# A change to a kernel

A Trainium2 kernel in Tile for eight cores. Each change is traced through the code before it is run; then its result is given, and at the end why.

## The inputs

From the reference program:

~~~python
kernel_name = 'mk_macaron_d1_jaxref_r8_874586'
~~~

The reference program's inputs, by name, type and shape, before any split over the cores:

~~~text
L0_attn_x: bfloat16 [1, 2048, 128]
L0_attn_w_kv_down: bfloat16 [128, 128]
L0_attn_w_kv_up: bfloat16 [128, 2048]
L0_attn_w_q: bfloat16 [128, 1024]
L0_attn_w_out: bfloat16 [1024, 128]
L0_ffn_rW: bfloat16 [128, 8]
L0_ffn_rb: bfloat16 [8]
L0_ffn_W1: bfloat16 [8, 128, 512]
L0_ffn_b1: bfloat16 [8, 512]
L0_ffn_W2: bfloat16 [8, 512, 128]
L0_ffn_b2: bfloat16 [8, 128]
L0_ffn_sW1: bfloat16 [2, 128, 512]
L0_ffn_sb1: bfloat16 [2, 512]
L0_ffn_sW2: bfloat16 [2, 512, 128]
L0_ffn_sb2: bfloat16 [2, 128]
~~~

## The kernel

This version passes the check below.

~~~python
import concourse.bass as bass
import concourse.tile as tile
from concourse import mybir
F32 = mybir.dt.float32
F16 = mybir.dt.float16
BF16 = mybir.dt.bfloat16
U32 = mybir.dt.uint32
I32 = mybir.dt.int32
ALU = mybir.AluOpType
ACT = mybir.ActivationFunctionType
AX = mybir.AxisListType
GROUPS = [list(range(8))]
LMIN, LMAX = 1e-35, 1e30
PAIRS = [(8, 9), (0, 1), (2, 3), (4, 5), (6, 7)]
def input_shard_spec():
    return {}
def kernel(tc, ins, outs):
    nc = tc.nc
    x_in = ins["L0_attn_x"]
    out = outs[0]
    cst = tc.alloc_tile_pool(name="cst", bufs=1)
    wrk = tc.alloc_tile_pool(name="wrk", bufs=2)
    big = tc.alloc_tile_pool(name="big", bufs=2, space=bass.MemoryType.PSUM)
    acc = tc.alloc_tile_pool(name="acc", bufs=4, space=bass.MemoryType.PSUM)
    def B(shape=(128, 1024), dt=F32):
        return big.tile(list(shape), dt, tag="b", name="b")
    def A(shape, dt=F32):
        return acc.tile(list(shape), dt, tag="a", name="a")
    sched = tc.manual_schedule(engines={mybir.EngineType.PE, mybir.EngineType.Activation, mybir.EngineType.DVE})
    sched.__enter__()
    ones32 = cst.tile([128, 128], F32, name="ones32")
    nc.gpsimd.memset(ones32[:], 1.0)
    id32 = cst.tile([128, 128], F32, name="id32")
    nc.gpsimd.affine_select(
        out=id32[:], in_=ones32[:], pattern=[[-1, 128]], compare_op=ALU.is_equal, fill=0.0, base=0, channel_multiplier=1
    )
    dm = cst.tile([128, 128], BF16, name="dm")
    nc.gpsimd.affine_select(
        out=dm[:], in_=id32[:], pattern=[[0, 128]], compare_op=ALU.not_equal, fill=-1.0, base=-127, channel_multiplier=1
    )
    nc.gpsimd.memset(dm[:, 127:128], 0.0)
    idp32 = cst.tile([128, 128], F32, name="idp32")
    nc.gpsimd.affine_select(
        out=idp32[:], in_=ones32[:], pattern=[[-1, 8], [-8, 16]], compare_op=ALU.is_equal, fill=0.0, base=0, channel_multiplier=1
    )
    iota = cst.tile([128, 8], F32, name="iota")
    nc.gpsimd.iota(iota[:], pattern=[[1, 8]], base=0, channel_multiplier=0, allow_small_or_imprecise_dtypes=True)
    pid = nc.sync.partition_id()
    x = cst.tile([128, 2, 128], BF16, name="x")
    xv = x_in.rearrange("o (h p r) c -> (o r) p h c", h=2, r=8, p=128)
    nc.sync.dma_start(out=x[:], in_=xv[bass.ds(pid, 1)].rearrange("o p h c -> (o p) h c"))
    W1 = cst.tile([128, 10, 512], BF16, name="W1")
    W1p = cst.tile([128, 10, 512], BF16, name="W1p")
    W2 = cst.tile([128, 10, 4, 128], BF16, name="W2")
    rW = cst.tile([128, 8], BF16, name="rW")
    rb = cst.tile([1, 8], BF16, name="rb")
    rWp = cst.tile([128, 8], F16, name="rWp")
    b2 = cst.tile([10, 128], BF16, name="b2")
    nc.scalar.dma_start(out=W1[:, 8:10, :], in_=ins["L0_ffn_sW1"].rearrange("e c h -> c e h"))
    nc.scalar.dma_start(out=rW[:], in_=ins["L0_ffn_rW"][:, :])
    nc.scalar.dma_start(out=rb[:], in_=ins["L0_ffn_rb"].rearrange("(o e) -> o e", o=1))
    def load1(p):
        a = PAIRS[p][0]
        nc.sync.dma_start(out=W1[:, a : a + 2, :], in_=ins["L0_ffn_W1"][a : a + 2].rearrange("e c h -> c e h"))
    def load2(p):
        a = PAIRS[p][0]
        w2 = ins["L0_ffn_W2"][a : a + 2] if a < 8 else ins["L0_ffn_sW2"]
        nc.sync.dma_start(out=W2[:, a : a + 2], in_=w2.rearrange("e (p k) d -> p e k d", k=4))
    for f, p in [(load1, 1), (load1, 2), (load2, 0), (load2, 1), (load1, 3), (load2, 2), (load1, 4), (load2, 3), (load2, 4)]:
        f(p)
    nc.gpsimd.dma_start(out=W1p[127:128, 8:10, :], in_=ins["L0_ffn_sb1"].rearrange("(o e) h -> o e h", o=1))
    nc.gpsimd.dma_start(out=W1p[127:128, 0:8, :], in_=ins["L0_ffn_b1"].rearrange("(o e) h -> o e h", o=1))
    nc.gpsimd.dma_start(out=b2[0:8, :], in_=ins["L0_ffn_b2"][:, :])
    nc.gpsimd.dma_start(out=b2[8:10, :], in_=ins["L0_ffn_sb2"][:, :])
    wd = cst.tile([128, 128], BF16, name="wd")
    nc.sync.dma_start(out=wd[:], in_=ins["L0_attn_w_kv_down"][:, :])
    wkv = cst.tile([128, 2, 128], BF16, name="wkv")
    for k in range(2):
        nc.sync.dma_start(out=wkv[:, k, :], in_=ins["L0_attn_w_kv_up"][:, bass.ds(pid * 128 + k * 1024, 128)])
    wq = cst.tile([128, 128], BF16, name="wq")
    nc.sync.dma_start(out=wq[:], in_=ins["L0_attn_w_q"][:, bass.ds(pid * 128, 128)])
    wo = cst.tile([128, 8, 128], BF16, name="wo")
    nc.sync.dma_start(out=wo[:], in_=ins["L0_attn_w_out"].rearrange("(r f) d -> f r d", f=128))
    warm = cst.tile([128, 512], BF16, name="warm")
    nc.vector.memset(warm[:], 0.0)
    tiny = cst.tile([1, 8], F32, name="tiny")
    nc.vector.memset(tiny[:], 0.0)
    nc.scalar.activation(tiny[:], tiny[:], ACT.Gelu)
    half = cst.tile([128, 2], F32, name="half")
    nc.vector.memset(half[:], -0.5)
    e127 = cst.tile([1, 128], BF16, name="e127")
    nc.vector.memset(e127[:], 0.0)
    nc.vector.memset(e127[:, 127:128], 1.0)
    def dummy(n):
        wp = A([128, 512])
        for i in range(n):
            nc.tensor.matmul(wp[:], lhsT=warm[:, 0:128], rhs=warm[:], start=True, stop=True)
    dummy(8)
    id16 = cst.tile([128, 128], F16, name="id16")
    nc.vector.tensor_copy(id16[:], id32[:])
    idb = cst.tile([128, 128], BF16, name="idb")
    nc.vector.tensor_copy(idb[:], id32[:])
    def fold(e, act):
        ps = A([128, 512])
        nc.tensor.matmul(ps[:], lhsT=dm[:], rhs=W1[:, e, :], start=True, stop=True)
        if act:
            nc.scalar.copy(W1p[0:127, e, :], ps[0:127, :])
        else:
            nc.vector.tensor_copy(W1p[0:127, e, :], ps[0:127, :])
    class St:
        pass
    def ln_new(n, nm):
        s = St()
        s.n, s.nm = n, nm
        s.st = wrk.tile([128, n, 6], F32, name="st" + nm)
        s.mv = wrk.tile([128, n, 2], F32, name="mv" + nm)
        s.rs = wrk.tile([128, n], F32, name="rs" + nm)
        s.xn = wrk.tile([128, n, 128], F16, name="xn" + nm)
        return s
    def ln1(s, src):
        s.src = src
        for t in range(s.n):
            nc.vector.bn_stats(s.st[:, t, :], src[t])
        for t in range(s.n):
            nc.vector.bn_aggr(s.mv[:, t, :], s.st[:, t, :])
        nc.vector.tensor_scalar(s.rs[:], s.mv[:, :, 1], 1e-5, None, ALU.add)
        s.pow = nc.gpsimd.tensor_tensor(s.rs[:], s.rs[:], half[:, 0 : s.n], op=ALU.pow)
    def ln2(s):
        for t in range(s.n):
            nc.vector.tensor_scalar(
                s.xn[:, t, :], s.src[t], s.mv[:, t, 0:1], s.rs[:, t : t + 1], ALU.subtract, ALU.mult
            )
    def ffn_new(n, nm):
        s = ln_new(n, nm)
        s.xT = wrk.tile([128, n, 128], F16, name="xT" + nm)
        s.wT = wrk.tile([10, n, 128], BF16, name="wT" + nm)
        s.w = wrk.tile([128, n, 8], F32, name="w" + nm)
        nc.vector.memset(s.xT[:], 1.0)
        nc.vector.memset(s.wT[:], 1.0)
        return s
    def ln3(s, pool=None):
        tp = (pool or A)([128, s.n, 128], F16)
        for t in range(s.n):
            nc.tensor.transpose(tp[:, t, :], s.xn[:, t, :], id16[:])
        nc.vector.tensor_copy(s.xT[0:127], tp[0:127])
    def route1(s):
        route1a(s)
        route1b(s)
    def route1a(s):
        n, nm = s.n, s.nm
        gp = A([128, n, 8])
        for t in range(n):
            nc.tensor.matmul(gp[:, t, :], lhsT=s.xT[:, t, :], rhs=rWp[:], start=True, stop=True)
        s.gp = gp
    def route1b(s):
        n, nm, gp = s.n, s.nm, s.gp
        g = wrk.tile([128, n, 8], F32, name="g" + nm)
        nc.vector.tensor_copy(g[:], gp[:])
        m8 = wrk.tile([128, n, 8], F32, name="m8" + nm)
        ix = wrk.tile([128, n, 8], U32, name="ix" + nm)
        s.ixf = wrk.tile([128, n, 2], F32, name="ixf" + nm)
        s.d = wrk.tile([128, n], F32, name="d" + nm)
        for t in range(n):
            nc.vector.max(out=m8[:, t, :], in_=g[:, t, :])
        nc.vector.tensor_tensor(s.d[:], m8[:, :, 0], m8[:, :, 1], op=ALU.subtract)
        for t in range(n):
            nc.vector.max_index(out=ix[:, t, :], in_max=m8[:, t, :], in_values=g[:, t, :])
        nc.vector.tensor_copy(s.ixf[:], ix[:, :, 0:2])
    def route2(s):
        nc.scalar.activation(s.d[:], s.d[:], ACT.Tanh, scale=0.5)
    def route3(s):
        n, nm = s.n, s.nm
        pp = wrk.tile([128, 2, n], F32, name="pp" + nm)
        w2 = wrk.tile([128, n, 8], F32, name="w2" + nm)
        nc.vector.tensor_scalar(pp[:, 0, :], s.d[:], 0.25, 0.25, ALU.mult, ALU.add)
        nc.vector.tensor_scalar(pp[:, 1, :], s.d[:], -0.25, 0.25, ALU.mult, ALU.add)
        for t in range(n):
            nc.vector.tensor_scalar(s.w[:, t, :], iota[:], s.ixf[:, t, 0:1], pp[:, 0, t : t + 1], ALU.is_equal, ALU.mult)
            nc.vector.tensor_scalar(w2[:, t, :], iota[:], s.ixf[:, t, 1:2], pp[:, 1, t : t + 1], ALU.is_equal, ALU.mult)
        nc.vector.tensor_tensor(s.w[:], s.w[:], w2[:], op=ALU.add)
    def route4(s):
        tw = A([8, s.n, 128])
        for t in range(s.n):
            nc.tensor.transpose(tw[:, t, :], s.w[:, t, :], id32[:])
        nc.vector.tensor_scalar(s.wT[0:8], tw[:], 4.0, None, ALU.mult)
    def unit_h(s, t, pair, apart=False):
        hp = None if apart else B((128, 2, 4, 128))
        ht = wrk.tile([128, 2, 4, 128], BF16, name="ht", tag="ht", bufs=6)
        for j, e in enumerate(pair):
            h = A([128, 4, 128])[:] if apart else hp[:, j]
            for k in range(4):
                nc.tensor.matmul(
                    h[:, k, :],
                    lhsT=W1p[:, e, :].rearrange("c (p k) -> c k p", k=4)[:, k, :],
                    rhs=s.xT[:, t, :],
                    start=True,
                    stop=True,
                )
            if apart:
                nc.scalar.activation(ht[:, j], h, ACT.Gelu)
        if not apart:
            nc.scalar.activation(ht[:], hp[:], ACT.Gelu)
        return ht
    def unit_y(s, t, pair, ht, res, final=None, first=0, res2=None):
        shared = pair[0] >= 8
        y = A([128, 2, 128])
        for j, e in enumerate(pair):
            o = 0 if shared else j
            for k in range(4):
                nc.tensor.matmul(
                    y[:, o, :],
                    lhsT=ht[:, j, k, :],
                    rhs=W2[:, e, k, :],
                    start=(k == 0 and (j == 0 or not shared)),
                    stop=(k == 3 and not shared),
                )
        if shared:
            nc.tensor.matmul(y[:, 0, :], lhsT=s.wT[:, t, :], rhs=b2[:], start=False, stop=True)
        def add(which=(0, 1)):
            if shared:
                nc.vector.scalar_tensor_tensor(
                    res, y[:, 0, :], 0.25, s.src[t] if pair == PAIRS[first] else res, op0=ALU.mult, op1=ALU.add
                )
            else:
                for j in (which,) if isinstance(which, int) else which:
                    e = pair[j]
                    if res2 is not None and j == 1:
                        if e == 1:
                            nc.vector.tensor_scalar(res2, y[:, 1, :], s.w[:, t, 1:2], None, ALU.mult)
                        else:
                            nc.vector.scalar_tensor_tensor(
                                res2, y[:, 1, :], s.w[:, t, e : e + 1], res2, op0=ALU.mult, op1=ALU.add
                            )
                        if e == 7:
                            nc.vector.tensor_tensor(res if final is None else final, res, res2, op=ALU.add)
                        continue
                    dst = final if (final is not None and e == 7) else res
                    add = s.src[t] if e == PAIRS[first][0] else res
                    nc.vector.scalar_tensor_tensor(
                        dst, y[:, j, :], s.w[:, t, e : e + 1], add, op0=ALU.mult, op1=ALU.add
                    )
        return add
    x1 = cst.tile([128, 2, 128], F32, name="x1")
    xb = cst.tile([128, 2, 128], F32, name="xb")
    xs = cst.tile([128, 2, 128], F16, name="xs")
    xg = [cst.tile([128, 8, 128], F16, name=f"xg{h}") for h in range(2)]
    s1 = ffn_new(2, "1")
    fold(8, 1)
    fold(9, 1)
    ps = A([128, 8])
    nc.tensor.matmul(ps[:], lhsT=dm[:], rhs=rW[:], start=True, stop=False)
    nc.tensor.matmul(ps[:], lhsT=e127[:], rhs=rb[:], start=False, stop=True)
    fold(0, 1)
    fold(1, 1)
    ln1(s1, [x[:, 0, :], x[:, 1, :]])
    nc.vector.tensor_copy(rWp[:], ps[:])
    ln2(s1)
    ln3(s1)
    fold(2, 0)
    fold(3, 1)
    qz = [cst.tile([128, 2048], F16, name=f"qz{h}") for h in range(2)]
    kz = [cst.tile([128, 2048], F16, name=f"kz{h}") for h in range(2)]
    va = cst.tile([128, 16, 2, 65], BF16, name="va")
    onA = cst.tile([128, 128], BF16, name="onA")
    one1 = cst.tile([128, 128], BF16, name="one1")
    onB = cst.tile([128, 128], BF16, name="onB")
    cm = cst.tile([128, 2, 32], F16, name="cm")
    offs = cst.tile([128, 2], F32, name="offs")
    kl = cst.tile([128, 2, 32], F16, name="kl")
    with tc.issue_after(s1.pow.ins):
        for a, lo in ((0, 64), (1, 0)):
            nc.gpsimd.memset(kz[a][lo : lo + 64, :].bitcast(U32), 0)
            nc.gpsimd.memset(kz[a][lo : lo + 1, :].bitcast(U32), 0x3C003C00)
            nc.gpsimd.memset(qz[a][lo : lo + 64, :].bitcast(U32), 0)
        nc.gpsimd.memset(onA[:], 1.0 / 256.0)
        nc.gpsimd.memset(one1[:], 1.0)
        nc.gpsimd.memset(onB[:], 0.0)
        nc.gpsimd.memset(onB[0:32, :], 1.0 / 64.0)
        nc.gpsimd.memset(offs[:, 0:1], -8.0 * 28.0)
        nc.gpsimd.memset(offs[:, 1:2], 0.0)
        nc.gpsimd.memset(kl[:], 0.0)
        nc.gpsimd.memset(cm[:], 0.0)
        nc.gpsimd.affine_select(
            out=cm[:],
            in_=cm[:],
            pattern=[[0, 2], [-1, 32]],
            compare_op=ALU.is_ge,
            fill=-60000.0,
            base=0,
            channel_multiplier=1,
        )
        nc.gpsimd.memset(va[:, :, :, 64:65], 1.0)
    units = [(0, 0), (1, 0), (0, 1), (1, 1), (0, 2), (1, 2), (0, 3), (0, 4), (1, 3), (1, 4)]
    hts = {}
    def H1(t, p):
        hts[t, p] = unit_h(s1, t, PAIRS[p])
    def ym(t, p):
        return unit_y(s1, t, PAIRS[p], hts[t, p], x1[:, t, :], first=1 - t, res2=xb[:, t, :])
    def Y1(t, p):
        ym(t, p)()
    sa = [ln_new(1, f"a{h}") for h in range(2)]
    ROW = (64, 0)
    def gather2(h, norm=True):
        if norm:
            ln2(sa[h])
        tp = A([128, 128], F16)
        nc.tensor.transpose(tp[:], sa[h].xn[:, 0, :], id16[:])
        nc.vector.tensor_copy(xs[:, h, :], tp[:])
        with tc.collective(replica_groups=GROUPS, shared_outs=[xg[h][:]], sems=1) as cc:
            cc.remote_dma_broadcast_einops(xg[h][:], xs[:, h, :], remote_sem=cc.sems[0], repeat="R p f -> S p R f")
            cc.wait_inc(cc.sems[0], 16, acquire=[xg[h][:]])
    sh = {}
    def shift1():
        sp = A([128, 2, 128])
        nc.tensor.matmul(sp[:, 0, 0:32], lhsT=wkv16[:, 0, :], rhs=xs[:, 0, 0:32], start=True, stop=True)
        nc.tensor.matmul(sp[:, 1, :], lhsT=wq16[:], rhs=xs[:, 0, :], start=True, stop=True)
        sh["ql"] = ql = wrk.tile([128, 128], F16, name="ql")
        nc.vector.tensor_copy(kl[0:64, 0, :], sp[0:64, 0, 0:32])
        nc.vector.tensor_copy(kl[64:128, 1, :], sp[64:128, 0, 0:32])
        nc.vector.tensor_copy(ql[:], sp[:, 1, :])
    def shift2():
        klf = kl[:].rearrange("p a k -> p (a k)")
        sp = A([128, 2, 2, 32])
        nc.tensor.matmul(sp[:, 0], lhsT=sh["ql"][:], rhs=klf, start=True, stop=True)
        nc.tensor.matmul(sp[:, 1], lhsT=sh["ql"][:], rhs=klf, start=True, stop=False)
        nc.tensor.matmul(sp[:, 1], lhsT=id16[:], rhs=cm[:].rearrange("p a k -> p (a k)"), start=False, stop=True)
        rmx = wrk.tile([128, 2, 2], F32, name="rmx")
        nc.vector.tensor_reduce(rmx[:], sp[:], axis=AX.X, op=ALU.max)
        sm = wrk.tile([128, 2], BF16, name="sm")
        with nc.allow_low_precision(reason="the shift cancels in the softmax"):
            nc.vector.tensor_reduce(sm[:], rmx[:], axis=AX.X, op=ALU.add)
        sh["sm"] = sm
    def shift2b():
        sm = sh["sm"]
        cp = A([128, 2])
        nc.tensor.matmul(cp[:, 0:1], lhsT=onA[:], rhs=sm[:, 0:1], start=True, stop=True)
        nc.tensor.matmul(cp[:, 1:2], lhsT=onB[:], rhs=sm[:, 1:2], start=True, stop=True)
        cv = wrk.tile([128, 2], F32, name="cv")
        nc.vector.tensor_tensor(cv[:], offs[:], cp[:], op=ALU.subtract)
        for lo, hi, col in ((32, 512, 0), (0, 32, 1)):
            for a in range(2):
                r = ROW[a]
                nc.vector.tensor_scalar(
                    qz[a][r : r + 1, lo:hi], kz[a][r : r + 1, lo:hi], cv[r : r + 1, col : col + 1], None, ALU.mult
                )
        sh["cv"] = cv
    def shift3(j, heads=(0, 1), eng=nc.gpsimd):
        for a in heads:
            r = ROW[a]
            c = slice(j * 512, j * 512 + 512)
            last = eng.tensor_scalar(qz[a][r : r + 1, c], kz[a][r : r + 1, c], sh["cv"][r : r + 1, 0:1], None, ALU.mult)
        return last
    idp = cst.tile([128, 128], BF16, name="idp")
    nc.gpsimd.tensor_copy(idp[:], idp32[:])
    wq16 = cst.tile([128, 128], F16, name="wq16")
    wdT = cst.tile([128, 128], BF16, name="wdT")
    wkv16 = cst.tile([128, 2, 128], F16, name="wkv16")
    H1(0, 0)
    route1(s1)
    route2(s1)
    H1(1, 0)
    fold(4, 0)
    route3(s1)
    H1(0, 1)
    fold(5, 0)
    H1(0, 2)
    fold(6, 0)
    fold(7, 1)
    y01 = ym(0, 1)
    H1(0, 3)
    H1(0, 4)
    route4(s1)
    y01()
    Y1(0, 2)
    Y1(0, 0)
    Y1(0, 3)
    Y1(0, 4)
    ln1(sa[0], [x1[:, 0, :]])
    ps = A([128, 128], BF16)
    nc.tensor.transpose(ps[:], wd[:], idb[:])
    nc.scalar.copy(wq16[:], wq[:])
    nc.scalar.copy(wdT[:], ps[:])
    H1(1, 1)
    ps = A([128, 256])
    nc.tensor.matmul(ps[:], lhsT=wdT[:], rhs=wkv[:], start=True, stop=True)
    nc.scalar.copy(wkv16[:], ps[:])
    H1(1, 2)
    y10 = ym(1, 0)
    y11 = ym(1, 1)
    H1(1, 3)
    y10()
    gather2(0)
    H1(1, 4)
    y11()
    y12 = ym(1, 2)
    shift1()
    y13 = ym(1, 3)
    y12()
    shift2()
    xf = [xg[h][:].rearrange("c r p -> c p r") for h in range(2)]
    def proj(w, dst, j, act, mid=None):
        ps = A([128, 512])
        nc.tensor.matmul(ps[:], lhsT=w, rhs=xf[j // 2][:, (j % 2) * 64 : (j % 2) * 64 + 64, :], start=True, stop=True)
        c = slice(j * 512, j * 512 + 512)
        for a, r in ((0, slice(0, 64)), (1, slice(64, 128))):
            (nc.scalar.copy if act[a] else nc.vector.tensor_copy)(dst[a][r, c], ps[r, :])
            if a == 0 and mid:
                mid()
    def kproj(j, act=(False, False), mid=None):
        proj(wkv16[:, 0, :], kz, j, act, mid)
    def qproj(j, act=(False, False)):
        proj(wq16[:], qz, j, act)
    xv16 = {}
    def vtok(j):
        xv16[j] = wrk.tile([128, 512], F16, name="xv16", bufs=4)
        return nc.gpsimd.tensor_copy(
            xv16[j][:].rearrange("c (p r) -> c p r", r=8), xf[j // 2][:, (j % 2) * 64 : (j % 2) * 64 + 64, :]
        )
    def vproj(j):
        vp = A([128, 512])
        for i in range(4):
            nc.tensor.matmul(
                vp[:, i * 128 : i * 128 + 128],
                lhsT=xv16[j][:, i * 128 : i * 128 + 128],
                rhs=wkv16[:, 1, :],
                start=True,
                stop=True,
            )
        nc.vector.tensor_copy(va[:, j * 4 : j * 4 + 4, :, 0:64], vp[:].rearrange("p (t a d) -> p t a d", t=4, a=2))
    ys = [cst.tile([128, 8, 128], BF16, name=f"ys{h}") for h in range(2)]
    yg = [cst.tile([128, 8, 128], BF16, name=f"yg{h}") for h in range(2)]
    def score(c, items):
        q0 = c * 512
        n = len(items)
        lo = max(0, items[0][0] - 4 * c) * 128
        o = lo if c != 1 and lo == 384 else 0
        s = B((128, 2, 512)) if n == 2 and not o else A([128, n, 512 - o])
        for i, (j, a) in enumerate(items):
            nc.tensor.matmul(
                s[:, i, lo - o : 512 - o], lhsT=kz[a][:, j * 128 : j * 128 + 128], rhs=qz[a][:, q0 + lo : q0 + 512], start=True, stop=True
            )
        p = wrk.tile([128, 2, 512], BF16, name="p", tag="p", bufs=8)
        nc.scalar.activation(p[:, 0:n, lo:512], s[:, 0:n, lo - o : 512 - o], ACT.Exp, scale=0.125)
        if items[0][0] >= 4 * c:
            sh["sel"] = nc.gpsimd.affine_select(
                out=p[:, :, lo : lo + 128],
                in_=p[:, :, lo : lo + 128],
                pattern=[[0, 2], [1, 128]],
                compare_op=ALU.is_ge,
                fill=0.0,
                base=0,
                channel_multiplier=-1,
            )
        return p
    def av(c, items, p, yp):
        for k, (j, a) in enumerate(items):
            for i in range(max(0, j - 4 * c), 4):
                nc.tensor.matmul(
                    yp[a][:, i, :],
                    lhsT=p[:, k, i * 128 : i * 128 + 128],
                    rhs=va[:, j, a, :],
                    start=(j == 0 and i == 0),
                    stop=False,
                    skip_group_check=True,
                )
    ls = cst.tile([128, 4, 2, 4], F32, name="ls")
    x1g = cst.tile([128, 8, 256], F32, name="x1g")
    def gather_x1():
        with tc.collective(replica_groups=GROUPS, shared_outs=[x1g[:]], sems=1) as cc:
            cc.remote_dma_broadcast_einops(
                x1g[:], x1[:].rearrange("p h c -> p (h c)"), remote_sem=cc.sems[0], repeat="R p f -> S p R f"
            )
            cc.wait_inc(cc.sems[0], 16, acquire=[x1g[:]])
    def check1():
        ok = wrk.tile([128, 32], F32, name="ok")
        l = ls[:].rearrange("p c a i -> p (c a i)")
        nc.vector.tensor_scalar(ok[:], l, LMIN, None, ALU.is_gt)
        nc.vector.scalar_tensor_tensor(ok[:], l, LMAX, ok[:], op0=ALU.is_lt, op1=ALU.mult)
        m = wrk.tile([128, 1], BF16, name="mok")
        nc.vector.tensor_reduce(m[:], ok[:], axis=AX.X, op=ALU.min)
        return m
    def check2(m):
        bad = A([128, 1])
        nc.tensor.matmul(bad[:], lhsT=one1[:], rhs=m[:], start=True, stop=True)
        nc.vector.tensor_scalar(xo[:, 0, 128:129], bad[:], -1.0, 128.0, ALU.mult, ALU.add)
    def finish1(c, a, yp, yn):
        rl = ls[:, c, a, :]
        nc.vector.reciprocal(rl, yp[:, :, 64])
        nc.vector.tensor_tensor(
            yn[:, :, a, :], yp[:, :, 0:64], rl.unsqueeze(2).to_broadcast([128, 4, 64]), op=ALU.mult
        )
    def finish2(c, yn, act=False):
        h = c // 2
        tp = A([128, 4, 128], BF16)
        for i in range(4):
            nc.tensor.transpose(tp[:, i, :], yn[:, i, :, :].rearrange("p a d -> p (a d)"), idp[:])
        o = (c % 2) * 64
        nc.vector.tensor_copy(
            ys[h][:, :, o : o + 64].rearrange("f s (i p) -> f i s p", i=4), tp[:].rearrange("f i (s p) -> f i s p", s=8)
        )
    def exchange(h):
        with tc.collective(replica_groups=GROUPS, shared_outs=[yg[h][:]], sems=1) as cc:
            cc.remote_dma_broadcast_einops(yg[h][:], ys[h][:], remote_sem=cc.sems[0], rearrange="R p S f -> S p R f")
            cc.wait_inc(cc.sems[0], 16, acquire=[yg[h][:]])
    x2 = cst.tile([128, 2, 128], F32, name="x2")
    x3 = cst.tile([128, 2, 128], F32, name="x3")
    xo = cst.tile([128, 2, 130], BF16, name="xo")
    nc.gpsimd.memset(xo[:, 0, 128:130], 0.0)
    og = [cst.tile([128, 8, 130 if h == 0 else 128], BF16, name=f"og{h}") for h in range(2)]
    ov = out.rearrange("o (h p r) f -> (o h) p r f", h=2, r=8, p=128)
    def outproj1a():
        op = A([128, 128])
        nc.tensor.matmul(op[:], lhsT=id32[:], rhs=x1[:, 1, :], start=True, stop=False)
        return op
    def outproj1b(op):
        for r in range(8):
            nc.tensor.matmul(op[:], lhsT=yg[1][:, r, :], rhs=wo[:, r, :], start=False, stop=(r == 7))
    def outproj(h):
        op = A([128, 128])
        for r in range(8):
            nc.tensor.matmul(op[:], lhsT=yg[h][:, r, :], rhs=wo[:, r, :], start=(r == 0), stop=(r == 7))
        nc.vector.tensor_tensor(x2[:, h, :], x1[:, h, :], op[:], op=ALU.add)
    def emit_out(h):
        with tc.collective(replica_groups=GROUPS, shared_outs=[og[h][:]], sems=1) as cc:
            cc.remote_dma_broadcast_einops(og[h][:], xo[:, h, 0 : og[h].shape[2]], remote_sem=cc.sems[0], repeat="R p f -> S p R f")
            cc.wait_inc(cc.sems[0], 16, acquire=[og[h][:]])
        nc.sync.dma_start(out=ov[h], in_=og[h][:, :, 0:128])
    sF = [None, None]
    def mk(h):
        sF[h] = ffn_new(1, f"2{h}")
    order = ["DDDD", "PPDDSDPDS", "PPSPDPSDPSDPSD", "PPSPPDPPDSPDSPDPPS"]
    steps = []
    for c in range(4):
        halves = [(j, a) for j in range(4 * c) for a in range(2)]
        if c == 3:
            halves[-3], halves[-2] = halves[-2], halves[-3]
        near = [[(j, 0), (j, 1)] for j in range(4 * c, 4 * c + 4)]
        if c < 2:
            near[2:] = near[:1:-1]
        for k in order[c]:
            if k == "D":
                steps.append((c, near.pop(0)))
            else:
                n = 2 if k == "P" else 1
                steps.append((c, halves[:n]))
                halves = halves[n:]
        assert not near and not halves
    def after(i, *fs):
        for f in fs:
            with tc.issue_after(i.ins):
                i = f()
    bg = {i: [] for i in range(len(steps) + 8)}
    def at(i, *fs):
        bg[i].extend(fs)
    at(0, lambda: vproj(0), lambda: y13())
    at(1, lambda: y14(), lambda: ln1(sa[1], [x1[:, 1, :]]))
    at(2, lambda: kproj(1), lambda: ln2(sa[1]), lambda: after(sa[1].pow, lambda: shift3(2, (0,))))
    at(6, lambda: gather2(1, False))
    at(8, lambda: vproj(1))
    at(8, lambda: shift3(2, (1,), nc.vector))
    at(10, lambda: qproj(2))
    at(12, lambda: after(sh["sel"], lambda: vtok(2), lambda: shift3(3), lambda: vtok(3)))
    at(14, lambda: kproj(2), lambda: gather_x1())
    at(16, lambda: vproj(2))
    at(20, lambda: exchange(0))
    at(22, lambda: mk(0), lambda: mk(1))
    at(21, lambda: qproj(3))
    at(28, lambda: kproj(3))
    at(30, lambda: vproj(3))
    at(34, lambda: outproj(0), lambda: ln1(sF[0], [x2[:, 0, :]]))
    at(36, lambda: ln2(sF[0]))
    at(37, lambda: ln3(sF[0]))
    at(38, lambda: route1(sF[0]))
    at(40, lambda: route2(sF[0]), lambda: route3(sF[0]))
    at(44, lambda: route4(sF[0]))
    vtok(0)
    vtok(1)
    kproj(0, (True, True))
    qproj(0, (False, True))
    nc.scalar.activation(tiny[:], tiny[:], ACT.Exp)
    shift2b()
    shift3(1)
    qproj(1)
    y14 = ym(1, 4)
    pend, fin = [], []
    emitted = [0]
    yps, yns, todo = {}, {}, {}
    def pop():
        c, items, p = pend.pop(0)
        if items[0] == (0, 0):
            yps[c] = [A([128, 4, 65]) for _ in range(2)]
            yns[c] = wrk.tile([128, 4, 2, 64], BF16, name="yn")
            todo[c] = [0, 1]
        av(c, items, p, yps[c])
        left = [it for s in pend + steps[emitted[0] :] if s[0] == c for it in s[1]]
        for a in list(todo[c]):
            if not any(it[1] == a for it in left):
                todo[c].remove(a)
                finish1(c, a, yps[c][a], yns[c])
        if left:
            return None
        return c, yns[c]
    def lag(c, items):
        if c == 0:
            return 4
        if items[0] == (0, 0):
            return 6 if c == 1 else 5
        return 4 if c > 1 and items[0][0] < 4 else 3
    def most(i):
        c = steps[i][0]
        left = sum(1 for s in steps[i:] if s[0] == c)
        return 2 if c < 2 or left <= 5 or len(pend) > 6 else 1
    for i, (c, items) in enumerate(steps):
        pend.append((c, items, score(c, items)))
        emitted[0] = i + 1
        while fin and fin[0][0] <= i:
            finish2(*fin.pop(0)[1])
        for f in bg[i]:
            f()
        n = 0
        while n < most(i) and len(pend) > lag(*pend[0][:2]):
            n += 1
            f = pop()
            if f:
                fin.append((i + 3, f))
    nc.scalar.activation(tiny[:], tiny[:], ACT.Gelu)
    ha = {}
    def H2(h, p, apart=False):
        ha[h, p] = unit_h(sF[h], 0, PAIRS[p], apart)
    def y2(h, p):
        return unit_y(sF[h], 0, PAIRS[p], ha[h, p], x3[:, h, :], xo[:, 0, 0:128] if h == 0 else None, first=h, res2=xb[:, h, :])
    while len(pend) > 1:
        pop()
    H2(0, 0)
    f = pop()
    H2(0, 1)
    finish2(*f)
    exchange(1)
    op = outproj1a()
    H2(0, 2)
    m = check1()
    y2(0, 0)()
    H2(0, 3)
    check2(m)
    H2(0, 4)
    outproj1b(op)
    ln1(sF[1], [op[:]])
    y2(0, 1)()
    ln2(sF[1])
    sF[1].src = [x2[:, 1, :]]
    nc.scalar.copy(x2[:, 1, :], op[:])
    ya = y2(0, 2)
    y3 = y2(0, 3)
    ya(0)
    ln3(sF[1], B)
    y4 = y2(0, 4)
    ya(1)
    H2(1, 1, True)
    route1a(sF[1])
    y3()
    route1b(sF[1])
    route2(sF[1])
    H2(1, 2)
    H2(1, 3)
    y4()
    route3(sF[1])
    y2(1, 1)()
    emit_out(0)
    H2(1, 4)
    route4(sF[1])
    y2(1, 2)()
    H2(1, 0)
    ht = ha[1, 0]
    y2(1, 3)()
    y2(1, 4)()
    ya = A([128, 128])
    for j in range(2):
        for k in range(4):
            nc.tensor.matmul(ya[:], lhsT=ht[:, j, k, :], rhs=W2[:, 8 + j, k, :], start=(j == 0 and k == 0), stop=False)
    nc.tensor.matmul(ya[:], lhsT=sF[1].wT[:, 0, :], rhs=b2[:], start=False, stop=True)
    nc.vector.scalar_tensor_tensor(xo[:, 1, 0:128], ya[:], 0.25, x3[:, 1, :], op0=ALU.mult, op1=ALU.add)
    fl = wrk.tile([1, 1], F32, name="fl")
    fli = wrk.tile([1, 1], I32, name="fli")
    nc.vector.tensor_reduce(fl[:], og[0][0:1, :, 128], axis=AX.X, op=ALU.max)
    nc.vector.tensor_copy(fli[:], fl[:])
    emit_out(1)
    sched.__exit__(None, None, None)
    flag = nc.values_load(fli[0:1, 0:1], min_val=0, max_val=128)
    with tc.If(flag > 0, preferred_fallthrough_block=False):
        slow = tc.alloc_tile_pool(name="slow", bufs=1)
        def T(shape, dt, name):
            return slow.tile(list(shape), dt, name=name)
        x32 = T([128, 2048], F32, "x32")
        for h in range(2):
            nc.vector.tensor_copy(x32[:, h * 1024 : h * 1024 + 1024], xg[h][:].rearrange("c r p -> c (r p)"))
        x2a = T([128, 16, 128], F32, "x2a")
        for h in range(2):
            nc.vector.tensor_copy(x2a[:, h * 8 : h * 8 + 8, :], x1g[:].rearrange("p r (h c) -> p r h c", h=2)[:, :, h, :])
        km = T([128, 2048], F32, "km")
        nc.gpsimd.iota(
            km[:], pattern=[[1024, 2], [1, 8], [8, 128]], base=0, channel_multiplier=-8, allow_small_or_imprecise_dtypes=True
        )
        thr = T([128, 16], F32, "thr")
        nc.gpsimd.iota(
            thr[:], pattern=[[1024, 2], [1, 8]], base=0, channel_multiplier=0, allow_small_or_imprecise_dtypes=True
        )
        wkh = T([128, 2, 64], BF16, "wkh")
        wqh = T([128, 64], BF16, "wqh")
        woh = T([64, 128], BF16, "woh")
        wk32 = T([128, 2, 64], F32, "wk32")
        wq32 = T([128, 64], F32, "wq32")
        kT = T([64, 2048], F32, "kT")
        qT = T([64, 2048], F32, "qT")
        v = T([128, 16, 64], BF16, "v")
        q1 = T([64, 128], F32, "q1")
        lim = T([128, 1], F32, "lim")
        sc = T([128, 2048], F32, "sc")
        mx = T([128, 1], F32, "mx")
        sl = T([128, 1], F32, "sl")
        p = T([128, 2048], BF16, "ps")
        pT = T([128, 16, 128], BF16, "pT")
        yn = T([128, 64], BF16, "yns")
        yT = T([64, 128], BF16, "yT")
        with tc.For_i(0, 16, 1) as h:
            wkv_up = ins["L0_attn_w_kv_up"]
            nc.sync.dma_start(out=wkh[:, 0, :], in_=wkv_up[:, bass.ds(h * 64, 64)])
            nc.sync.dma_start(out=wkh[:, 1, :], in_=wkv_up[:, bass.ds(h * 64 + 1024, 64)])
            nc.sync.dma_start(out=wqh[:], in_=ins["L0_attn_w_q"][:, bass.ds(h * 64, 64)])
            nc.sync.dma_start(out=woh[:], in_=ins["L0_attn_w_out"][bass.ds(h * 64, 64), :])
            ps = A([128, 128])
            nc.tensor.matmul(ps[:], lhsT=wdT[:], rhs=wkh[:].rearrange("p k d -> p (k d)"), start=True, stop=True)
            nc.vector.tensor_copy(wk32[:].rearrange("p k d -> p (k d)"), ps[:])
            nc.vector.tensor_copy(wq32[:], wqh[:])
            for j in range(4):
                c = slice(j * 512, j * 512 + 512)
                for w, dst in ((wk32[:, 0, :], kT), (wq32[:], qT)):
                    ps = A([64, 512])
                    nc.tensor.matmul(ps[:], lhsT=w, rhs=x32[:, c], start=True, stop=True)
                    nc.vector.tensor_copy(dst[:, c], ps[:])
            for j in range(2):
                ps = A([128, 8, 64])
                for i in range(8):
                    t = j * 8 + i
                    nc.tensor.matmul(
                        ps[:, i, :], lhsT=x32[:, t * 128 : t * 128 + 128], rhs=wk32[:, 1, :], start=True, stop=True
                    )
                nc.vector.tensor_copy(v[:, j * 8 : j * 8 + 8, :], ps[:])
            with tc.For_i(0, 16, 1) as t:
                nc.vector.tensor_copy(q1[:], qT[:, bass.ds(t * 128, 128)])
                nc.vector.tensor_copy(lim[:], thr[:, bass.ds(t, 1)])
                nc.vector.tensor_scalar(sc[:], km[:], lim[:], -1e30, ALU.is_gt, ALU.mult)
                for j in range(4):
                    c = slice(j * 512, j * 512 + 512)
                    ps = A([128, 512])
                    nc.tensor.matmul(ps[:], lhsT=q1[:], rhs=kT[:, c], start=True, stop=True)
                    nc.vector.tensor_tensor(sc[:, c], sc[:, c], ps[:], op=ALU.add)
                nc.vector.tensor_reduce(mx[:], sc[:], axis=AX.X, op=ALU.max)
                nc.vector.tensor_scalar(mx[:], mx[:], -0.125, None, ALU.mult)
                nc.scalar.activation(p[:], sc[:], ACT.Exp, scale=0.125, bias=mx[:])
                nc.vector.tensor_reduce(sl[:], p[:], axis=AX.X, op=ALU.add)
                nc.vector.reciprocal(sl[:], sl[:])
                for j in range(4):
                    ps = A([128, 4, 128], BF16)
                    for i in range(4):
                        k = (j * 4 + i) * 128
                        nc.tensor.transpose(ps[:, i, :], p[:, k : k + 128], idb[:])
                    nc.vector.tensor_copy(pT[:, j * 4 : j * 4 + 4, :], ps[:])
                ps = A([128, 64])
                for i in range(16):
                    nc.tensor.matmul(ps[:], lhsT=pT[:, i, :], rhs=v[:, i, :], start=(i == 0), stop=(i == 15))
                nc.vector.tensor_scalar(yn[:], ps[:], sl[:], None, ALU.mult)
                ps = A([64, 128], BF16)
                nc.tensor.transpose(ps[:], yn[:], idb[:])
                nc.vector.tensor_copy(yT[:], ps[:])
                ps = A([128, 1, 128])
                nc.tensor.matmul(ps[:, 0, :], lhsT=yT[:], rhs=woh[:], start=True, stop=True)
                nc.vector.tensor_tensor(x2a[:, bass.ds(t, 1), :], x2a[:, bass.ds(t, 1), :], ps[:], op=ALU.add)
        x2t = T([128, 1, 128], F32, "x2t")
        x3t = T([128, 128], F32, "x3t")
        oall = T([128, 16, 128], BF16, "oall")
        with tc.For_i(0, 16, 1) as t:
            nc.vector.tensor_copy(x2t[:], x2a[:, bass.ds(t, 1), :])
            f = ffn_new(1, "s")
            ln1(f, [x2t[:, 0, :]])
            ln2(f)
            ln3(f)
            route1(f)
            route2(f)
            route3(f)
            route4(f)
            for pair in PAIRS:
                unit_y(f, 0, pair, unit_h(f, 0, pair), x3t[:])()
            nc.vector.tensor_copy(oall[:, bass.ds(t, 1), :], x3t[:].rearrange("p (o c) -> p o c", o=1))
        for h in range(2):
            nc.sync.dma_start(out=ov[h], in_=oall[:, h * 8 : h * 8 + 8, :])
        slow.release()
    for p in (acc, big, wrk, cst):
        p.release()
~~~

## The check

Each version is built for the chip and then run in the instruction-level simulator with its race detector on. The run must end, and the outputs must be finite and agree with the reference within bounds. A version can fail by a data race, a semaphore race, a deadlock, NaN or inf, wrong values, a read of memory that it has not written, or a refusal by the build. The simulator fills memory that was never written with NaN and refuses most reads of bytes that still belong to an earlier tile. Tile gives a tile its slot at its first write; tiles of one tag take their slots in the order in which the code first writes them, while other ready work may be reordered; a deadlock over slots is found when the kernel is built. The race detector takes semaphore waits and drains, with what follows from them, as order. Queue order serves between TensorE's matmuls and transposes, except in the row-tile case below; on another engine it does not order a compute instruction's write after an earlier compute instruction's read, whatever the distance. It also counts as data races, when nothing orders them, two engines on one PSUM bank and 32-partition quadrant, reads included; two matmuls from different row tiles of one tiling mode into one bank and quadrant; and two Pool instructions in which different Q7 cores both read or both write the same 16 partitions, the cores being counted from each operand's start partition. A wait on an engine's compute instruction covers its earlier compute instructions. Most reads of SBUF or PSUM bytes last written under another tensor's name are refused, padding included.

## Change 1, to the kernel above

~~~diff
--- before.py
+++ after.py
@@ -123,8 +123,7 @@
             nc.vector.bn_stats(s.st[:, t, :], src[t])
         for t in range(s.n):
             nc.vector.bn_aggr(s.mv[:, t, :], s.st[:, t, :])
-        nc.vector.tensor_scalar(s.rs[:], s.mv[:, :, 1], 1e-5, None, ALU.add)
-        s.pow = nc.gpsimd.tensor_tensor(s.rs[:], s.rs[:], half[:, 0 : s.n], op=ALU.pow)
+        s.pow = nc.gpsimd.scalar_tensor_tensor(s.rs[:], s.mv[:, :, 1], 1e-5, half[:, 0 : s.n], op0=ALU.add, op1=ALU.pow)
     def ln2(s):
         for t in range(s.n):
             nc.vector.tensor_scalar(
@@ -667,9 +666,9 @@
     y2(1, 1)()
     emit_out(0)
     H2(1, 4)
-    route4(sF[1])
     y2(1, 2)()
     H2(1, 0)
+    route4(sF[1])
     ht = ha[1, 0]
     y2(1, 3)()
     y2(1, 4)()
~~~

### Trace

1. The diff has two hunks.
- `ln1`: two instructions become one. The VectorE add into `s.rs` and the in-place Pool `pow` are replaced by one Pool `scalar_tensor_tensor`, which reads `s.mv[:, :, 1]` and `half[:, 0 : s.n]` and writes `s.rs`. No tag, bank or explicit semaphore is touched.
- Tail: `route4(sF[1])` moves from before `y2(1, 2)()` to after `H2(1, 0)`. This touches tag "a" order in PSUM, and `s.w` and `s.wT` of `sF[1]`.

2. Arithmetic of the new line. The form used elsewhere, `scalar_tensor_tensor(res, y, 0.25, src, op0=mult, op1=add)`, computes (in0 op0 scalar) op1 in1. Here that is (var + 1e-5) pow half, and `nc.vector.memset(half[:], -0.5)` makes it 1/sqrt(var + 1e-5). The operand order puts the base first, as in the removed `tensor_tensor(s.rs, half, op=pow)`. The base is positive, so no NaN arises. The value matches the old one.

3. Shapes. For `s1`, n=2: `mv[:, :, 1]` is [128, 2] with step 2, `rs` is [128, 2] and `half[:, 0:2]` is [128, 2]. For `sa`, `sF` and the slow path's `f`, n=1 and all are [128, 1]. All are F32 and start at partition 0, with the partition as dim 0.

4. Legality on Pool. Are any operands in PSUM? `ln1(sF[1], [op[:]])` has a PSUM source, but only `bn_stats` on VectorE reads `src`; `mv`, `rs` and `half` come from `wrk` and `cst`, which are SBUF. The PSUM ban on GpSimd is therefore not met. Does Pool take the two-op form with `pow`? The passing code uses `pow` on Pool in `tensor_tensor`, and `tensor_scalar` on Pool in `shift3`, but no printed Pool line uses `scalar_tensor_tensor`. The Trainium skill does not say whether Pool has that instruction. This stays a residual build risk; nothing printed shows a refusal.

5. Who writes the bytes first? `bn_aggr(s.mv[:, t, :], ...)` writes both columns for every t before the new read, and `half` is filled by an early memset. `s.rs` is fully written by the new instruction before `ln2` reads `s.rs[:, t : t + 1]`. No read of unwritten bytes is left by dropping the add.

6. Ordering. DVE writes `mv`, then Pool reads it: a cross-engine dependency on tracked tiles. Pool writes `rs`, then DVE `ln2` reads it, as before. A later writer of `mv` takes a tile slot whose release depends on every accessor, Pool now included. Within Pool, all cores work on their own 16 partitions from start partition 0, so no core reads another core's output. The two-input instruction can contend with DVE for the shared port, which costs time only.

7. Uses of `s.pow`. `tc.issue_after(s1.pow.ins)` and `after(sa[1].pow, ...)` need a Pool instruction handle. The new call is on `nc.gpsimd`, and `shift3` already passes a Pool builder's return through `i.ins`. At step 2, `ln1(sa[1], ...)` was issued in step 1, so the attribute exists. This closes.

8. Moved `route4`: who needs `s.wT` between the old and new places? `y2(1, 2)` has pair (2, 3), not shared; it uses `s.w`, written in `route3(sF[1])`, which precedes it. `H2(1, 0)` reads `W1p` and `s.xT`, not `wT`. The reader is `lhsT=sF[1].wT[:, 0, :]` in the last matmul group, after the new place. `y2(1, 3)` and `y2(1, 4)` do not read it. Row 8 and 9 ones come from `memset(s.wT[:], 1.0)` in `ffn_new`, still before the row 0–7 write.

9. Slots of "a" (4 bufs). Old first-write order: y11, tw, y12, y13, y14, `ya`. New: y11, y12, tw, y13, y14, `ya`. Each is drained by a DVE instruction issued right after it: the `add` for y12, then the multiply by 4.0 for `tw`. Under manual order PE runs y12, H2(1,0), tw, y13. Can H2(1,0) block tw for ever? Its "b" tile waits for a Gelu on ACT over an earlier "b" tile, and that Gelu does not wait for `tw` or for `wT`. No cycle closes.

10. Slots of "ht" (6). The order stays 00, 01, 02, 03, 04, 11, 12, 13, 14, 10. The tenth takes the slot of 03, whose reader `y3` was created earlier on PE. Unaffected.

11. PSUM conflicts. `tw` is its own tile in its own bank, read only by DVE after PE's transpose. The accumulating group in `ya` opens later in another tile. `emit_out(0)` reads `xo[:, 0]`, which neither hunk changes.

12. Weighing. The moved block keeps every reader after its writer and forms no slot cycle. The riskiest new access is Pool's read of `mv`, closed by the preceding `bn_aggr` writes and Tile's dependency tracking. The remaining doubt is step 4's instruction form at build. The forecast is a pass.

Verdict before the run: it passes the check (chance of passing: 80 in 100).

### Result

The version was refused by the build.

~~~text
ValueError: I-213: Engine Pool is invalid for TensorScalarPtr instruction. Must be DVE. A scalar_tensor_tensor runs only on the Vector engine (DVE), and the compiler refuses the program. Use nc.vector.scalar_tensor_tensor
~~~

## Trying a fix

Step 4 left this very form as its build risk. I-213 names Engine Pool: the changed `s.pow` line puts `scalar_tensor_tensor` on `nc.gpsimd`, and the message allows only DVE. Since `issue_after(s1.pow.ins)` holds back Pool memsets, the repair keeps one Pool instruction, with -0.5 immediate. Other such calls use `nc.vector`.

~~~diff
--- before.py
+++ after.py
@@ -124,5 +124,5 @@
         for t in range(s.n):
             nc.vector.bn_aggr(s.mv[:, t, :], s.st[:, t, :])
-        s.pow = nc.gpsimd.scalar_tensor_tensor(s.rs[:], s.mv[:, :, 1], 1e-5, half[:, 0 : s.n], op0=ALU.add, op1=ALU.pow)
+        s.pow = nc.gpsimd.tensor_scalar(s.rs[:], s.mv[:, :, 1], 1e-5, -0.5, ALU.add, ALU.pow)
     def ln2(s):
         for t in range(s.n):
~~~

`shift3` already runs `tensor_scalar` on Pool, and the two-op form is used on VectorE, so the refused instruction is gone while add and pow stay fused. The value is still (var + 1e-5) pow -0.5. `half` is merely unused. The new risk is whether Pool takes `pow` with an immediate exponent, which no printed line shows; the moved `route4` looks sound by steps 8 to 10. A pass is likely. Chance of passing: 84 in 100.

The patched version was refused by the build.

~~~text
AssertionError: tensor_scalar on nc.gpsimd: op0=add and op1=pow must each be one of bypass, add, subtract, mult, max, min, is_equal, is_gt, is_ge, is_le, is_lt, the Pool engine's TENSOR_SCALAR op set (neuron-cc: NCC_IXCG966 "Instruction engine check failed (Pool)"; a bit-vector op pair is a Vector-engine-only form there, NCC_IBIR766). not_equal and the bit-vector ops run on nc.vector.tensor_scalar; divide, pow, mod and abs_max on neither engine's tensor_scalar
~~~

### A second try, on top of the first

The run shows that the first cause was right but the patch fell short: I-213 is gone, and the replacement is refused instead. The message concerns the patched `s.pow` line, with op0=add and op1=pow. Pool's `tensor_scalar` set holds add but not pow, and the message rules pow out of `tensor_scalar` on either engine, so moving that line to `nc.vector` would not help. The exponent has to be a tensor again, as in the original `tensor_tensor` with `half`, which built. The repair therefore adds 1e-5 by a Pool `tensor_scalar` with one op, then raises `s.rs` by that `tensor_tensor`. Both steps stay on Pool, which keeps the change's move of the add off DVE, and `s.pow` stays the last Pool instruction. No other printed `tensor_scalar` names pow.

~~~diff
--- before.py
+++ after.py
@@ -124,5 +124,6 @@
         for t in range(s.n):
             nc.vector.bn_aggr(s.mv[:, t, :], s.st[:, t, :])
-        s.pow = nc.gpsimd.tensor_scalar(s.rs[:], s.mv[:, :, 1], 1e-5, -0.5, ALU.add, ALU.pow)
+        nc.gpsimd.tensor_scalar(s.rs[:], s.mv[:, :, 1], 1e-5, None, ALU.add)
+        s.pow = nc.gpsimd.tensor_tensor(s.rs[:], s.rs[:], half[:, 0 : s.n], op=ALU.pow)
     def ln2(s):
         for t in range(s.n):
~~~

Add is in the printed Pool set, a `tensor_scalar` with None as second scalar already runs there in `shift3`, and the `tensor_tensor` pow is the original line. Both instructions start at partition 0, so each core reads only what it wrote, and Tile orders the pair over `s.rs`. The values equal the original ones. What remains is a fault in the moved `route4` that the two refusals hid; its readers and slots argue against one. Chance of passing: 93 in 100.

The patched version passed the check.

The run confirms that Pool takes the add and the `tensor_tensor` pow as two instructions; the moved `route4` passed beside them but was not tested alone, and the patched version was not run on a chip. The patch cures the fault and gives up the fusion; the add could also return to `nc.vector`. The forecast's "each core reads only what it wrote" is false: DVE wrote `s.mv` and `half`.

## Why change 1 failed

The engine chosen for this form of instruction decides the case; shapes, dtypes, values and order play no part. That rule comes from the build's message. Before the change, the add was an `nc.vector.tensor_scalar` and the power an `nc.gpsimd.tensor_tensor`, each a form that its engine takes. `ln1` also serves both `sa`, both `sF` and the slow path's `f`, so one mended body covers them all.

On a chip. The build refuses this version, so no program exists and nothing reaches a chip.

The trace in hindsight. Step 4 reached the right place and weighed it too lightly. It noted that "no printed Pool line uses `scalar_tensor_tensor`", then ended with "nothing printed shows a refusal". That discounted the risk on the absence of a rule, and step 12 carried it as a doubt beneath a forecast of a pass.

`pow` on Pool in `tensor_tensor` and the `tensor_scalar` of `shift3` were weak support, since neither is the fused instruction with a scalar and a second tensor. The printed code pointed the other way: every `scalar_tensor_tensor` sat on `nc.vector`, and the removed pair split the work between DVE and Pool. The first try repeated the inference: it cited the one-op `tensor_scalar` of `shift3` on Pool and the two-op form on VectorE, named `pow` with an immediate exponent as the open risk, and still forecast a pass. The build refused that too.

Step 9's old and new slot orders both match the code, though `y11` to `y14` there stand for `y2(1, 1)` to `y2(1, 4)`, while the code gives those names to the adds of `s1`. Steps 8 and 9, which decide the moved `route4`, hold, and the patched version passes with it in its new place.

To carry over. When a change puts a new form of instruction on an engine, fused or moved there, check that this engine accepts that exact form with those operations; its accepting each operation in other forms does not show it, and here `scalar_tensor_tensor` is accepted only on the Vector engine.
